# A change to a kernel

A Trainium2 kernel in raw Bass. Each change is traced through the code before it is run; then its result is given, and at the end why.

## The inputs

From the reference program:

~~~python
kernel_name = 'mk_seq_preln_d2_jaxref_r4_bf4af1'
~~~

The reference program's inputs, by name, type and shape:

~~~text
L0_attn_x: float32 [8, 512, 256]
L0_attn_W_in: float32 [256, 1024]
L0_attn_conv_k: float32 [4, 256, 512]
L0_attn_conv_b: float32 [512]
L0_attn_W_x: float32 [512, 96]
L0_attn_W_dt: float32 [64, 512]
L0_attn_b_dt: float32 [512]
L0_attn_A_log: float32 [512, 16]
L0_attn_D: float32 [512]
L0_attn_W_out: float32 [512, 256]
L0_ffn_ln1_w: float32 [256]
L0_ffn_ln1_b: float32 [256]
L0_ffn_ln2_w: float32 [256]
L0_ffn_ln2_b: float32 [256]
L0_ffn_conv_w: float32 [256, 1, 3]
L0_ffn_attn_w: float32 [256, 768]
L0_ffn_proj_w: float32 [256, 256]
L0_ffn_router_w: float32 [256, 4]
L0_ffn_expert_wv: float32 [4, 256, 2048]
L0_ffn_expert_proj: float32 [4, 1024, 256]
L1_attn_W_in: float32 [256, 1024]
L1_attn_conv_w: float32 [512, 1, 4]
L1_attn_ln_gamma: float32 [512]
L1_attn_ln_beta: float32 [512]
L1_attn_W_xproj: float32 [512, 33]
L1_attn_A_param: float32 [512, 16]
L1_attn_D: float32 [512]
L1_attn_W_out: float32 [512, 256]
L1_ffn_Wg: float32 [16, 256]
L1_ffn_bias_corr: float32 [16]
L1_ffn_W1: float32 [16, 128, 256]
L1_ffn_W2: float32 [16, 256, 128]
L1_ffn_Ws1: float32 [256, 256]
L1_ffn_Ws2: float32 [256, 256]
~~~

## The kernel

This version passes the check below. Parts that the changes do not touch are left out, as marked.

~~~python
from contextlib import ExitStack
import numpy as np
import concourse.bass as bass
from concourse import mybir
from concourse.alu_op_type import AluOpType as ALU
F32 = mybir.dt.float32
BF16 = mybir.dt.bfloat16
I32 = mybir.dt.int32
ACT = mybir.ActivationFunctionType
AX = mybir.AxisListType
NB = 8
T = 512
C = 256
LN_EXP = "natural_log_exp_and_others"
FLAT = "p a b -> p (a b)"
# ... lines 16 to 20 left out
        self.t, self.at, self.end = tensor, start, end
    def take(self, shape, dt=F32, parts=128):
        n = int(np.prod(shape))
        w = n if dt == F32 else (n + 1) // 2
        a = self.t[0:parts, self.at:self.at + w]
        self.at += w
        assert self.at <= self.end, (self.at, self.end)
        if dt != F32:
            a = a.bitcast(dt)
        if len(shape) == 2:
            a = a.rearrange("p (a b) -> p a b", b=shape[1])
        elif len(shape) == 3:
            a = a.rearrange("p (a b c) -> p a b c", b=shape[1], c=shape[2])
        return a
class Own:
    def __init__(self, sem):
        self.sem, self.n = sem, 0
    def tick(self):
        self.n += 1
        return self.sem, 1
    def now(self):
        return self.sem, self.n
class Turns:
    def __init__(self, bufs, sems, before=None):
        self.bufs, self.sems, self.n = bufs, sems, len(bufs)
        self.before = before or [0] * len(bufs)
    def buf(self, use):
        return self.bufs[use % self.n]
    def over(self, use):
        return self.sems[use % self.n], 1
    def done(self, use):
        return self.sems[use % self.n], use // self.n + 1 + self.before[use % self.n]
class Landings:
    def __init__(self, sems, before):
        self.sems, self.n, self.before = sems, len(sems), before
    def over(self, use):
        return self.sems[use % self.n], 16
    def done(self, use):
        return self.sems[use % self.n], 16 * (use // self.n + 1) + self.before[use % self.n]
def b3(ap, n, shape):
    return ap.unsqueeze(n).to_broadcast(shape)
class Machine:
# ... lines 63 to 68 left out
        self.banks = [PS[:, i, :] for i in range(8)]
        self.LO, self.MID, self.HI = 8960, 8960 + 8192, NF
        self.X = Arena(self.Z, 0, NF).take([32, 256])
        con = Arena(self.Z, 8192, 8192 + 768)
        self.ident = con.take([128])
        self.identb = con.take([128], BF16)
        self.maskb = con.take([128], BF16)
        self.vec = {}
        self.vv = con.take([NV])
        at = 0
# ... lines 79 to 84 left out
        self.posy = con.take([32]).bitcast(I32)
        self.R2 = Arena(self.Z, 8960, 8960 + 8192).take([32, 256])
        self.at, self.kept = None, {0: [], 1: []}
        self.own = {n: Own(self.sem(f"own_{n}")) for n in ("dve", "act", "pool")}
# ... lines 89 to 99 left out
    def sem(self, name):
        if self.at is None:
            return self.st.enter_context(self.nc.semaphore(name))
        kept = self.kept[self.at % 2]
        if self.taken == len(kept):
            kept.append(self.st.enter_context(self.nc.semaphore(name)))
        self.taken += 1
        return kept[self.taken - 1]
# ... lines 108 to 110 left out
        self.at, self.taken = n, 0
# ... lines 112 to 118 left out
    def ring(self, bufs, uses, at=0):
        n = len(bufs)
        before = self.free_n[at:at + n]
# ... lines 122 to 124 left out
    def landings(self, at, n, uses):
        before = self.land_n[at:at + n]
        for i in range(n):
            self.land_n[at + i] += 16 * len(range(i, uses, n))
        return Landings(self.land[at:at + n], before)
# ... lines 130 to 133 left out
        for sem in self.kept[n % 2]:
# ... lines 135 to 138 left out
        ins = e.bn_stats(s6[:, i, :], src(i))
# ... lines 140 to 142 left out
        ins = e.bn_aggr(mv[:, i, :], s6[:, i, :])
# ... lines 144 to 152 left out
        ins = e.tensor_scalar(dst(i), src(i), mv[:, i, 0:1], r[:, i:i + 1], ALU.subtract, ALU.mult)
# ... lines 154 to 156 left out
class StageA:
    def __init__(self, m):
        self.m = m
        ar = Arena(m.Z, m.LO, m.HI)
# ... lines 161 to 184 left out
        self.sums = [m.nc.dram_tensor(f"sums{q}", [128, 3, 512], F32, kind="Internal").ap() for q in range(4)]
        self.aa = [m.PS[:, 2 * f:2 * f + 2, :] for f in range(2)]
        self.turned = m.banks[4:6]
        self.scr = [m.nc.dram_tensor(f"rows_b{q}", [16, 512], F32, kind="Internal").ap() for q in range(2)]
# ... lines 189 to 217 left out
        if step[0] in ("conv", "step") and step[1] == 0:
# ... lines 219 to 227 left out
    def over(self, *step):
        n = self.RINGS[step[0]]
        return self.rings[n].done(self.uses[n][step])
# ... lines 231 to 294 left out
    def walk(self, **do):
        for what, *at in self.steps:
            if what in do:
                do[what](*at)
# ... lines 299 to 334 left out
        self.walk(spill=spill, fill=fill, recall=recall)
    def pe(self, e):
        K = 16 * NB
        m, s, ident = self.m, self.s, self.m.ident
# ... lines 339 to 440 left out
        def proj(b, j, q):
# ... lines 442 to 467 left out
        self.walk(win=win, tap=tap, flip=flip, lift=lift, conv=conv, mix=mix, mixc=mixc, side=side, step=step, turn=turn, back=back, proj=proj,
                  last_back=last_back, last_proj=last_proj)
    def act(self, e):
        K = 16 * NB
        m, s, own, vec = self.m, self.s, self.m.own["act"], self.m.vec
# ... lines 473 to 516 left out
        def silu(b):
# ... lines 518 to 570 left out
        self.walk(won=won, tapped=tapped, rstd=rstd, norm=norm, flipped=flipped, lifted=lifted, conved=conved, silu=silu, siluc=siluc, mixed=mixed, softh=softh,
                  stepped=stepped, soft=soft, drive=drive, turn=turn)
    def dve(self, e):
        K = 16 * NB
        m, s, own, vec = self.m, self.s, self.m.own["dve"], self.m.vec
# ... lines 576 to 686 left out
        self.walk(won=won, tapped=tapped, stats=stats, minus=minus, sided=sided, clip=clip, cliph=cliph, duh=duh, recur=recur, turn=turn, gate=gate,
                  back_to_x=back_to_x, join=join, last_gate=last_gate, last_x=last_x)
# ... lines 689 to 724 left out
        self.walk(du=du, fill=fill, add=add, odd=odd)
class Route:
    NE, REG, FILLS = 4, 33 * 128, 32
    AT = (0, 1, 2, 3, 5, 6, 8, 10, 17, 18, 20, 22, 24, 26)
    PIECES = len(AT)
    def __init__(self, m, ar, stage):
        self.m, self.b, NE = m, stage, self.NE
# ... lines 732 to 734 left out
        self.tab = ar.take([32 + 35 + 8 + 1])
        self.oh = ar.take([32, 4])
        self.ohb = ar.take([32, 4], BF16)
        self.run = ar.take([4])
        self.pos = ar.take([32])
        self.posi = ar.take([32]).bitcast(I32)
        self.rt = ar.take([4, 4])
        self.sb, self.nb = take_stats(ar), ar.take([4])
        self.lg, self.gt, self.eq = ar.take([4, 4]), ar.take([4, 4, 4]), ar.take([4, 4, 4])
        self.rows_n = m.nc.dram_tensor("rows_n", [NE * self.REG, 256], F32, kind="Internal").ap()
        self.s = {n: m.lasting("r_" + n) for n in (
            "d_r", "d_fill", "moments", "rstd", "nb", "nt", "prod", "ob", "posi", "d_rows")}
        self.nt, self.h2 = {}, {}
# ... lines 748 to 752 left out
    def pe_steps(self, e):
# ... lines 754 to 758 left out
        def route(b, p):
# ... lines 760 to 776 left out
            elif p == 8:
                o = bank("route", b, 8)
                e.wait_ge(s["ob"], b + 1)
                oh = self.ohb[:, 4 * b:4 * b + 4, :].rearrange(FLAT)
# ... lines 781 to 787 left out
    def act_steps(self, e):
        m, s, ring, uses, vec = self.m, self.s, self.b.ring, self.b.uses, self.m.vec
# ... lines 790 to 814 left out
        s, own = self.s, self.m.own["dve"]
# ... lines 816 to 820 left out
    def dve_steps(self, e):
        m, s, own, ring, uses = self.m, self.s, self.m.own["dve"], self.b.ring, self.b.uses
        lg, gt, eq, a, ebase = self.lg, self.gt, self.eq, self.rt, self.tab[:, 67:75]
        def route(b, p):
            o, shape = self.oh[:, 4 * b:4 * b + 4, :], [128, 4, 4, 4]
# ... lines 826 to 889 left out
class StageB:
# ... lines 891 to 906 left out
        ar = Arena(m.Z, m.MID, m.HI)
# ... lines 908 to 917 left out
        self.parts = [ar.take([3, 512], BF16) for _ in range(2)]
# ... lines 919 to 930 left out
        self.route = Route(m, ar, self)
        self.scr = [m.nc.dram_tensor(f"scr{i}", [128, 3, 512], BF16, kind="Internal").ap() for i in range(6)]
# ... lines 933 to 940 left out
        for step in self.steps + [("route", NB - 1, p) for p in range(Route.PIECES)]:
# ... lines 942 to 948 left out
        for step in self.uses:
# ... lines 950 to 956 left out
        for step in self.steps:
# ... lines 958 to 993 left out
    def walk(self, **do):
        for what, *at in self.steps:
            if what in do:
                do[what](*at)
# ... lines 998 to 1009 left out
    def sp(self, e):
# ... lines 1011 to 1027 left out
        def load(w):
            if w >= 2 * NB:
                return
            if w >= 3:
                e.wait_ge(s["st"], 20 * (w - 2))
            for which in range(2):
                e.wait_ge(self.d_scr[which], 16 * (w + 1))
                order = (0, 1, 0, 2, 0, 1, 2, 1) if which else (0, 0, 1, 0, 2, 1, 1, 2)
                for row, part in enumerate(order):
                    e.dma_start(self.stacks[which][w % 3][16 * row:16 * row + 16],
                                self.scr[w % 3 + 3 * which][:, part, :].rearrange("(h j) t -> j h t", j=16)).then_inc(
                                    self.d_stack[which][w % 3], 16)
        self.walk(low=low, load=load)
    def pe(self, e):
        m, s, ring, ident = self.m, self.s, self.ring, self.m.ident
# ... lines 1043 to 1090 left out
        def rows(g):
# ... lines 1092 to 1153 left out
        self.walk(flip=flip, heads=heads, swap=swap, values=values, most=most, rows=rows, weight=weight, pv=pv, back=back,
                  feature=feature, project=project, route=self.route.pe_steps(e))
    def act(self, e):
        m, s, ring, own, vec = self.m, self.s, self.ring, self.m.own["act"], self.m.vec
# ... lines 1158 to 1164 left out
        def flipped(b):
            e.wait_ge(s["hc"], b + 1)
            if b >= 4:
                e.wait_ge(*self.made["route", b - 4, 4, 1])
                e.wait_ge(self.route.s["d_rows"], 64 * (b - 3))
            for kb in range(2):
                r = self.uses["flip", b, kb]
                e.wait_ge(*self.made["flip", b, kb])
                e.activation(self.hp[:, kb, 2:514], ring.buf(r), ACT.Identity, bias=vec["ln1b"][:, kb:kb + 1],
                             scale=vec["ln1w"][:, kb:kb + 1]).then_inc(*ring.over(r))
        def high(b, j4):
            g = 4 * b + j4
            e.wait_ge(*ring.done(self.uses["swap", b, j4]))
            if g >= 2:
                e.wait_ge(self.d_scr[g % 2], 16 * (g // 2))
            e.activation(self.parts[g % 2][:, 0, :], self.kr[g % 2], ACT.Copy).then_inc(s["hi"], 1)
        def middle(b, j4):
            g = 4 * b + j4
            e.wait_ge(s["sub"], g + 1)
            e.activation(self.parts[g % 2][:, 1, :], self.kr[g % 2], ACT.Copy).then_inc(s["mid"], 1)
        def valued(b, i2):
# ... lines 1186 to 1189 left out
            e.activation(self.vt[b % 2][:, 2 * i2:2 * i2 + 2, :, 0:16],
                         ring.buf(r).rearrange("p (a h c) -> p a h c", a=2, c=16), ACT.Copy).then_inc(*ring.over(r))
        def rowed(g, p):
            r, x = self.end_use["rows", g], self.mp[g % 2]
            if p == 0:
                e.wait_ge(s["rows"], g + 1)
                if g >= 2:
                    e.wait_ge(s["st"], 20 * (g - 1))
                e.activation(x[0:8, :], self.end[0:8, :], ACT.Copy).then_inc(s["mhi"], 1)
            elif p == 2:
                e.wait_ge(s["end"], r + 1)
                e.activation(x[32:40, :], self.rest[32:40, :], ACT.Copy).then_inc(s["mmid"], 1)
# ... lines 1202 to 1210 left out
        def pved(q):
# ... lines 1212 to 1214 left out
            e.activation(self.yq, self.pvb, ACT.Copy).then_inc(s["yq"], 1)
        def featured(g):
# ... lines 1217 to 1222 left out
            e.activation(self.yf[:, g % 2, :], self.end, ACT.Copy).then_inc(s["end"], 1)
        self.walk(rstd=rstd, rstd2=rstd2, flipped=flipped, high=high, middle=middle, valued=valued, rowed=rowed, weight=weight,
                  pved=pved, featured=featured, route=self.route.act_steps(e))
    def dve(self, e):
        m, s, ring, own = self.m, self.s, self.ring, self.m.own["dve"]
# ... lines 1228 to 1236 left out
        def stats(b):
            dve_stats(e, own, lambda i: m.X[:, 4 * b + i, :], self.sb).then_inc(s["moments"], 1)
# ... lines 1239 to 1251 left out
        def taps(b, kb):
            w = m.vec["convw"]
            for k in range(2):
                e.wait_ge(*ring.done(self.uses["flip", b, k]))
# ... lines 1256 to 1264 left out
        def turned(b, j4):
            r = self.uses["heads", b, j4]
            if b or j4:
                e.wait_ge(*ring.done(self.uses["swap", b - (j4 == 0), (j4 - 1) % 4]))
# ... lines 1269 to 1272 left out
        def swapped(b, j4):
            g, r = 4 * b + j4, self.uses["swap", b, j4]
            e.wait_ge(*self.made["swap", b, j4])
            e.wait_ge(*ring.done(self.uses["heads", b, j4]))
# ... lines 1277 to 1279 left out
        def most(q, u):
            n, g = 10 * q + u, q // 2
            e.wait_ge(s["sc"], n + 1)
            if q % 2 == 0 and u == 0 and g >= 2:
                e.wait_ge(s["rows"], g - 1)
# ... lines 1285 to 1292 left out
        def rowed(g, p):
            x = self.mp[g % 2]
            if p == 1:
# ... lines 1296 to 1298 left out
                e.tensor_tensor(self.rest[32:40, :], self.end[0:8, :], x[0:8, :], ALU.subtract).then_inc(s["end"], 1)
            elif p == 3:
                e.wait_ge(s["mmid"], g + 1)
                e.tensor_tensor(x[64:72, :], self.rest[32:40, :], x[32:40, :], ALU.subtract).then_inc(s["mlow"], 1)
# ... lines 1303 to 1312 left out
        def projected(b, j):
            r = self.end_use["project", b, j]
            e.wait_ge(s["pj"], 2 * b + j + 1)
            rr = m.R2[:, 4 * b + 2 * j:4 * b + 2 * j + 2, :].rearrange(FLAT)
            e.tensor_tensor(rr, rr, self.end, ALU.add).then_inc(s["end"], 1)
        self.walk(consts=consts, stats=stats, norm=norm, stats2=stats2, norm2=norm2, taps=taps, turned=turned, swapped=swapped, most=most,
                  rowed=rowed, backed=backed, projected=projected, route=self.route.dve_steps(e))
    def pool(self, e):
# ... lines 1321 to 1323 left out
        for x in self.vt:
            e.memset(x[:, :, :, 16:32], 1.0)
        e.memset(self.hp[:, :, 0:2], 0.0).then_inc(s["hc"], 1)
        def rest(b, j4):
            g = 4 * b + j4
            r, p3 = self.kr[g % 2], self.parts[g % 2]
            e.wait_ge(s["hi"], g + 1)
            e.tensor_tensor(r, r, p3[:, 0, :], ALU.subtract).then_inc(s["sub"], 1)
        def low(b, j4):
            g = 4 * b + j4
            r, p3 = self.kr[g % 2], self.parts[g % 2]
            e.wait_ge(s["mid"], g + 1)
            e.tensor_tensor(p3[:, 2, :], r, p3[:, 1, :], ALU.subtract).then_inc(s["p3"], 1)
        def fill(i):
# ... lines 1338 to 1377 stand in the diff
                do[what](at)
    def sp(self, e):
        m, d, s = self.m, self.m.d, self.s
        def load(x):
            e.dma_start(self.wv[:, 4096 * x:4096 * (x + 1)].rearrange("p (k m) -> p k m", k=2),
                        d["L0_ffn_expert_wv"][x].rearrange("(k p) m -> p k m", p=128)).then_inc(self.d_cv, 16)
        for x in range(self.NE):
            load(x)
        e.wait_ge(s["ht"], 2)
# ... lines 1387 to 1547 stand in the diff
        for p in range(Route.PIECES):
            route(NB - 1, p)
        e.wait_ge(s["slot"], 1)
        e.wait_ge(self.route.s["d_rows"], 64 * NB)
# ... lines 1552 to 1559 stand in the diff
class StageD:
    def __init__(self, m, c):
        self.m, self.c = m, c
        ar = Arena(m.Z, m.LO, m.HI)
        self.An = ar.take([4, 512])
        self.wout = ar.take([4, 256])
        self.win = ar.take([2, 1024])
        self.wxp = ar.take([4, 33])
        self.rep = ar.take([4, 128])
        self.pick = ar.take([32])
        self.dcol = ar.take([4])
        self.sb, self.sb2 = take_stats(ar), take_stats(ar)
        self.pj = ar.take([4, 33])
# ... lines 1573 to 1577 left out
        self.nt = ar.take([4, 256])
# ... lines 1579 to 1586 left out
        self.wb, self.tb, self.ob = m.banks[0:2], m.banks[2], m.banks[3]
        self.steps = self.order()
        self.uses = {}
        for step in self.steps:
# ... lines 1591 to 1594 left out
        self.s = {n: m.sem("d_" + n) for n in (
# ... lines 1596 to 1642 left out
    def walk(self, **do):
        for what, *at in self.steps:
            if what in do:
                do[what](*at)
# ... lines 1647 to 1655 left out
    def pe(self, e):
        m, s, ring, ident = self.m, self.s, self.ring, self.m.ident
        def bank(*step):
            r = self.use(*step)
            if r >= 4:
                e.wait_ge(*ring.done(r - 4))
            return ring.buf(r)
        def flip(b, kb):
            e.wait_ge(s["nt"], b + 1)
# ... lines 1665 to 1668 left out
        def lift(b, c):
            if b == 0:
                e.wait_ge(s["d_w"], 64)
            for kb in range(2):
                e.wait_ge(*ring.done(self.use("flip", b, kb)))
# ... lines 1674 to 1683 left out
        def back(b, kb):
            for i in range(4):
                e.wait_ge(*ring.done(self.use("turnx", b, i)))
# ... lines 1687 to 1690 left out
        def xproj(b):
            for kb in range(4):
                e.wait_ge(*ring.done(self.use("back", b, kb)))
# ... lines 1694 to 1725 left out
        def proj(w):
# ... lines 1727 to 1732 left out
        self.walk(flip=flip, lift=lift, turnx=turnx, back=back, xproj=xproj, rep=rep, sum=sums, turnw=turnw,
                  proj=proj)
    def act(self, e):
        m, s, ring, own, vec = self.m, self.s, self.ring, self.m.own["act"], self.m.vec
# ... lines 1737 to 1757 left out
        def silu(b):
            e.wait_ge(s["conv"], 4 * b + 4)
            e.activation(self.xc, self.xc, ACT.Silu).then_inc(s["xc"], 1)
            for c in range(4, 8):
                e.wait_ge(*ring.done(self.use("lift", b, c)))
# ... lines 1763 to 1792 left out
        self.walk(decay=decay, rstd=rstd, flipped=flipped, lifted=lifted, silu=silu, rstd2=rstd2, xf=xf,
                  soft=soft, grow=grow, wout=wout)
    def dve(self, e):
        m, s, ring, own, vec = self.m, self.s, self.ring, self.m.own["dve"], self.m.vec
# ... lines 1797 to 1888 left out
        self.walk(consts=consts, bound=bound, stats=stats, lifted=lifted, taps=taps, stats2=stats2, xn=xn, pj=pj, clip=clip, scalars=scalars,
                  scale=scale, gate=gate, acc=acc)
# ... lines 1891 to 1928 left out
        self.walk(fetch=fetch, zx=zx, scale=scale, norm=norm)
class StageE:
    NE, R, CAP, NG = 16, 6, 6 * 512 + 256, 12
    NQ = 8 * R + 16
    NS = 2 * NQ
    ROW = 258
    SEQ = (0, 1, 2, 6, 3, 4, 5, 7)
    BEGIN = (0, 2, 4, 6, 10, 16, 22, 28)
# ... lines 1937 to 1940 left out
    def __init__(self, m):
        self.m = m
        R, NE = self.R, self.NE
        ar = Arena(m.Z, m.LO, m.HI)
# ... lines 1945 to 1953 left out
        self.tab = ar.take([45])
# ... lines 1955 to 1957 left out
        self.iota, self.ebase, self.t256, self.pcol = self.tab[:, 0:16], self.tab[:, 16:32], self.tab[:, 32:44], self.tab[:, 44:45]
# ... lines 1959 to 1965 left out
        self.nt = ar.take([4, 256])
# ... lines 1967 to 1973 left out
        self.oh, self.tmp = ar.take([16, 16]), ar.take([16, 16])
# ... lines 1975 to 1977 left out
        self.a, self.run = ar.take([4, 16]), ar.take([16])
# ... lines 1979 to 1982 left out
        self.cmp, self.tl, self.pre, self.c2, self.c3 = ar.take([16, 12]), ar.take([16]), ar.take([16]), ar.take([16]), ar.take([16])
        self.es, self.off, self.loc, self.col = ar.take([1]), ar.take([1]), ar.take([1]), ar.take([2])
        self.slot = ar.take([256]).bitcast(I32)
# ... lines 1986 to 1990 left out
        self.hs = [self.nf[q // 2][:, q % 2, :] for q in range(4)]
# ... lines 1992 to 1994 left out
        self.yo = [ar.take([512]) for _ in range(4)]
        self.up, self.down = m.banks[0:2], m.banks[2:6]
        self.ub, self.db, self.hb = [b[:, 0:256] for b in m.banks[0:3]], m.banks[3:6], m.banks[6:8]
# ... lines 1998 to 2007 left out
        self.first, self.last = self.order()
# ... lines 2009 to 2040 left out
    def order(self):
        first, work = [], self.dense(6)
        start, last = self.BEGIN[self.SEQ.index(6)] + 8, self.BEGIN[-1] + 8
# ... lines 2044 to 2055 left out
        for n, step in enumerate(self.dense(7)):
# ... lines 2057 to 2060 left out
    def walk(self, steps, do):
        for what, *at in steps:
            if what in do:
                do[what](*at)
# ... lines 2065 to 2129 left out
    def pe(self, e):
        m, s, ring, ident = self.m, self.s, self.ring, self.m.ident
# ... lines 2132 to 2151 left out
        def places(b):
# ... lines 2153 to 2156 left out
            oh = self.ohb.rearrange(FLAT)
# ... lines 2158 to 2200 left out
        expert = {}
# ... lines 2202 to 2213 left out
        def ups(q):
# ... lines 2215 to 2225 left out
        def downs(q):
            e.wait_ge(s["pm"], q + 1)
            if q >= 3:
                e.wait_ge(s["py"], q - 2)
            at = expert.pop(q)
            for h in range(2):
                ins = e.matmul(self.db[q % 3][:, 256 * h:256 * (h + 1)], self.hm[q % 4][:, 128 * h:128 * (h + 1)],
                               self.w2f[:, bass.ds(at, 256)], start=True, stop=True)
            ins.then_inc(s["pd"], 1)
        self.walk(self.pairs, {"heads": heads, "ups": ups, "downs": downs})
        self.walk(self.last, {"hidden": hidden, "down": down})
    def act(self, e):
        m, s, ring, own = self.m, self.s, self.ring, self.m.own["act"]
# ... lines 2239 to 2278 left out
        def ups(q):
            e.wait_ge(s["pu"], q + 1)
            e.activation(self.rp[q % 4], self.ub[q % 3], ACT.Relu).then_inc(s["pr"], 1)
        def downs(q):
            e.wait_ge(s["pd"], q + 1)
            if q >= 4:
                for c in (2 * q - 8, 2 * q - 7):
                    e.wait_ge(*self.scattered(c))
            for h in range(2):
                ins = e.activation(self.yo[q % 4][:, 256 * h:256 * (h + 1)], self.db[q % 3][:, 256 * h:256 * (h + 1)], ACT.Copy,
                                   scale=self.g[:, q % self.NG, h, 256:257])
            ins.then_inc(s["py"], 1)
# ... lines 2291 to 2293 left out
    def dve(self, e):
        m, s, ring, own = self.m, self.s, self.ring, self.m.own["dve"]
        f3 = "p a b c -> p (a b) c"
        R = self.R
# ... lines 2298 to 2306 left out
        def stats(b):
            if self.k(b):
                e.wait_ge(s["nt"], self.k(b))
            dve_stats(e, own, lambda i: m.X[:, 4 * b + i, :], self.sb).then_inc(s["moments"], 1)
# ... lines 2311 to 2316 left out
        def choose(b):
            sc, ms, gv, oh, tmp = self.sc, self.ms, self.gv, self.oh, self.tmp
            scf, gvf = sc.rearrange(FLAT), gv.rearrange(FLAT)
            e.wait_ge(*ring.done(self.uses["logits", b, 0]))
# ... lines 2321 to 2328 left out
            shape = [128, 4, 4, 4]
# ... lines 2330 to 2360 left out
            e.tensor_reduce(self.cw[b - 6], tmp.rearrange("p (i j) e -> p i e j", j=4), AX.X, ALU.add).then_inc(s["chosen"], 1)
        def spots(b):
# ... lines 2363 to 2366 left out
            e.tensor_tensor(self.run, self.run, o[:, 64:80], ALU.add).then_inc(*ring.over(r))
# ... lines 2368 to 2371 left out
        def table():
            e.wait_ge(*ring.done(self.uses["places", R - 1, 0]))
            e.tensor_copy(self.ends, self.run).then_inc(s["ends"], 1)
# ... lines 2375 to 2386 left out
            e.tensor_scalar(self.col[:, 0:1], self.es, 15.0, 256.0, ALU.min, ALU.mult).then_inc(s["flat"], 1)
            r = self.uses["turn"]
            e.wait_ge(s["prod"], r + 1)
            e.tensor_copy(self.slot[0:1, :], ring.buf(r)[0:1, 0:256]).then_inc(*ring.over(r))
            e.wait_ge(*ring.done(r))
            e.engine_nop().then_inc(s["slot"], 1)
        def down(b, x, i):
            u = self.dnx[b, x, i]
            e.wait_ge(s["dn"], u + 1)
# ... lines 2396 to 2408 left out
        def heads(q):
            e.wait_ge(s["ht"], q + 1)
# ... lines 2411 to 2414 left out
            e.tensor_copy(self.wq[q % 4], self.w1f[:, bass.ds(at, 256)]).then_inc(s["hs"], 1)
        def ups(q):
# ... lines 2417 to 2419 left out
            e.tensor_tensor(self.hm[q % 4], self.rp[q % 4], self.ub[q % 3], ALU.mult).then_inc(s["pm"], 1)
# ... lines 2421 to 2431 left out
    def pool(self, e):
        m, s, own = self.m, self.s, self.m.own["pool"]
# ... lines 2434 to 2445 left out
        def downs(q):
            e.wait_ge(s["py"], q + 1)
            for c in (2 * q, 2 * q + 1):
                if c >= 8:
                    e.wait_ge(*self.scattered(c - 8))
                e.indirect_dma_start(m.rows_z, bass.IndirectOffsetOnAxis(ap=self.gi[:, q % self.NG, c % 2, 257:258], axis=0),
                                     self.yo[q % 4][:, 256 * (c % 2):256 * (c % 2 + 1)], None).then_inc(self.d_y[c % 8], 16)
        self.walk(self.first, {"spread": spread})
        self.walk(self.pairs, {"downs": downs})
def program(nc, d, out_dram):
    st = ExitStack()
    with st:
# ... lines 2458 to 2462 left out
        with nc.Block() as block:
# ... lines 2464 to 2484 left out
            def _(e):
                for n, g in enumerate(stages):
# ... lines 2487 to 2490 left out
_RAW = ["L0_attn_x", "L0_attn_W_in", "L0_attn_conv_k", "L0_attn_W_x", "L0_attn_W_dt", "L0_attn_W_out",
        "L0_ffn_proj_w", "L0_ffn_router_w", "L0_ffn_expert_wv", "L0_ffn_expert_proj", "L1_attn_W_in",
        "L1_attn_W_xproj", "L1_attn_W_out"]
def _shape_constants():
    f = np.float32
    eye = np.eye(128, dtype=f)
    p = np.arange(128)
    mask = np.where(p[None, :] > p[:, None], f(-1e30), f(0)).astype(f)
    sel = np.zeros((96, 32, 128), f)
    for n in range(32):
        for r in range(3):
            sel[32 * r + n, n, :] = 1
    inv = (f(1.0) / f(10000.0) ** (np.arange(0, 16, 2, dtype=f) / f(16))).astype(f)
    fr = np.arange(512, dtype=f)[:, None] * inv[None, :]
    emb = np.concatenate([fr, fr], axis=1).astype(f)
    cos, sin = np.cos(emb).astype(f).T, np.sin(emb).astype(f).T
    sin = np.concatenate([sin[8:], -sin[:8]], axis=0)
    cos, sin = np.tile(cos, (8, 1)), np.tile(sin, (8, 1))
    rope = np.concatenate([cos * f(0.25), sin * f(0.25), cos, sin], axis=1)
    tri = np.broadcast_to((np.arange(16)[None, :] < np.arange(16)[:, None]).astype(f).reshape(1, 256), (128, 256))
# ... lines 2511 to 2518 stand in the diff
    tabe[:, 0:16] = np.arange(16)
    tabe[:, 16:32] = (6 * 512 + 256) * np.arange(16)
    tabe[:, 32:44] = 256 * np.arange(12)
    tabe[:, 44] = p
    at = np.arange(96)
    dest = (2048 * (at // 16) + 512 * (at // 4 % 4) + at % 4)[None, :] + 4 * p[:, None]
    pads = np.zeros((32, 128, 258), f)
    pads.view(np.int32)[:, :, 257] = 4 * 6 * 512 + np.arange(32 * 128).reshape(32, 128)
    return {"tabe": tabe, "dest": dest.astype(np.int32), "pads": pads, "upper": (p[:, None] < p[None, :]).astype(f), "tab": tab, "ident": eye, "mask": mask,
            "swap": np.ascontiguousarray(eye[p ^ 8]),
            "sel": sel.reshape(96, 4096), "rope": rope.astype(f),
            "tri": np.ascontiguousarray(tri)}, even[:, None], (1 - even)[:, None]
def _cols(v):
    v = np.asarray(v)
    v = v.reshape(v.shape[0] // 128, 128, -1)
    return np.ascontiguousarray(v.transpose(1, 0, 2)).reshape(128, -1)
def kernel(**inputs):
# ... lines 2536 to 2541 left out
    arrays["vecs"] = np.concatenate(
        [_cols(x["L0_attn_conv_b"]), _cols(x["L0_attn_b_dt"]), _cols(x["L0_attn_D"]), _cols(x["L0_attn_A_log"]),
         _cols(x["L0_ffn_ln1_w"]), _cols(x["L0_ffn_ln1_b"]), _cols(x["L0_ffn_ln2_w"]), _cols(x["L0_ffn_ln2_b"]),
         _cols(x["L0_ffn_conv_w"]), _cols(x["L1_attn_conv_w"]), _cols(x["L1_attn_ln_gamma"]),
         _cols(x["L1_attn_ln_beta"]), even, odd], axis=1)
# ... lines 2547 to 2565 left out
~~~

## The check

Each version is built for the chip and then run in the instruction-level simulator with its race detector on. The run must end, and the outputs must be finite and agree with the reference within bounds. A version can fail by a data race, a semaphore race, a deadlock, NaN or inf, wrong values, a read of memory that it has not written, or a refusal by the build. The simulator fills memory that was never written with NaN and refuses most reads of bytes that still belong to an earlier tile.

## Change 1, to the kernel above

~~~diff
--- before.py
+++ after.py
@@ -1338,40 +1338,50 @@
             self.route.fill(e, i)
         self.walk(rest=rest, low=low, fill=fill, route=self.route.pool_steps(e))
 class StageC:
-    NE, NS = 4, 35
+    NE, WIDE, NS = 4, 17, 19
     def __init__(self, m, route):
         self.m, self.route = m, route
-        NE, NS, posy = self.NE, self.NS, m.posy
-        self.posy, self.pos, self.oh, self.run, self.tab = posy, route.pos, route.oh, route.run, route.tab
+        NE, NS = self.NE, self.NS
+        self.posy, self.pos, self.oh, self.run, self.tab = m.posy, route.pos, route.oh, route.run, route.tab
         ar = Arena(m.Z, m.MID, m.HI - 1380)
         self.wv = ar.take([NE * 4096])
         self.we = ar.take([NE * 2048])
-        self.rt = ar.take([16])
-        self.cmp, self.tb = ar.take([4, NS]), ar.take([5])
-        self.es, self.loc, self.st0 = ar.take([NS]), ar.take([NS]), ar.take([NS])
+        self.cmp, self.ev, self.len, self.seg = ar.take([4, 32]), ar.take([4]), ar.take([8]), ar.take([9])
+        self.base, self.step = ar.take([8]), ar.take([8])
+        self.c2, self.c3 = ar.take([NS, 8]), ar.take([NS, 8])
+        self.es, self.at = ar.take([NS]), ar.take([2, NS])
         self.esi = ar.take([NS]).bitcast(I32)
-        self.start = ar.take([NS]).bitcast(I32)
+        self.start = ar.take([2 * NS]).bitcast(I32)
+        self.later, self.ohx = ar.take([4]), ar.take([32, 4])
+        self.ones8, self.thr, self.y = ar.take([8]), ar.take([32]), ar.take([32])
         self.nt, self.h2 = ar.take([4, 256]), ar.take([2, 512])
         route.nt[NB - 1], route.h2[NB - 1] = [self.nt[:, i, :] for i in range(4)], self.h2
-        self.gr = [ar.take([256]) for _ in range(4)]
-        self.hs = [ar.take([2, 128]) for _ in range(2)]
-        self.sg = [ar.take([2, 512]) for _ in range(2)]
-        self.af = [ar.take([8, 128]) for _ in range(2)]
-        self.yo = [ar.take([256]) for _ in range(3)]
-        self.gy = [self.af[j // 4].rearrange(FLAT)[:, 256 * (j % 4):256 * (j % 4) + 256] for j in range(8)]
+        both = self.h2.rearrange(FLAT), self.nt.rearrange(FLAT)
+        self.gr = [both[i // 4][:, 256 * (i % 4):256 * (i % 4) + 256] for i in range(8)]
+        self.hs = [ar.take([2, 256]) for _ in range(2)]
+        self.sg = [ar.take([8, 256]) for _ in range(2)]
+        self.yo = [ar.take([256]) for _ in range(4)]
+        self.gb, self.vb, self.hb, self.db = m.banks[0:2], m.banks[2:4], m.banks[4], m.banks[5:7]
         self.rows_n = route.rows_n
-        self.rows_y = m.nc.dram_tensor("rows_y", [NS * 128, 256], F32, kind="Internal").ap()
+        self.rows_y = m.nc.dram_tensor("rows_y", [NS * 256, 256], F32, kind="Internal").ap()
         self.s = {n: m.sem("c_" + n) for n in (
-            "slot", "posy", "ht", "hs", "up", "silu", "mul", "flp", "fa", "fv", "dn", "y")}
+            "slot", "posy", "ht", "hs", "up", "silu", "mul", "dn", "y")}
         self.d_cv, self.d_we = m.sem("c_d_cv"), m.sem("c_d_we")
-        self.d_rows = [m.sem(f"c_d_rows{i}") for i in range(3)]
-        self.d_gr = m.landings(0, 4, NS)
+        self.d_rows = [m.sem(f"c_d_rows{i}") for i in range(4)]
+        self.halves = [(c, h) for c in range(NS) for h in range(2 if c < self.WIDE else 1)]
+        self.nth = {ch: k for k, ch in enumerate(self.halves)}
+        self.d_gr = m.landings(0, 8, len(self.halves))
         self.slots = [("head", 0), ("head", 1)]
         for c in range(NS + 1):
-            for what, i in (("ups", c), ("rows", c + 4), ("head", c + 2), ("downs", c - 1),
-                            ("flips", c)):
+            for what, i in (("ups", c), ("rows", c + 4), ("head", c + 2), ("downs", c - 1)):
                 if 0 <= i < NS:
                     self.slots.append((what, i))
+    def parts(self, c):
+        return range(2 if c < self.WIDE else 1)
+    def width(self, c):
+        return 256 if c < self.WIDE else 128
+    def last(self, c):
+        return self.nth[c, self.parts(c)[-1]] + 1
     def walk(self, **do):
         for what, at in self.slots:
             if what in do:
@@ -1387,161 +1397,154 @@
         for x in range(self.NE):
             e.dma_start(self.we[:, 2048 * x:2048 * (x + 1)].rearrange("p (k m) -> p k m", k=8),
                         d["L0_ffn_expert_proj"][x].rearrange("(k p) m -> p k m", p=128)).then_inc(self.d_we, 16)
-        for c in range(self.NS):
-            e.wait_ge(s["y"], c + 1)
-            e.dma_start(self.rows_y[128 * c:128 * (c + 1)], self.yo[c % 3]).then_inc(self.d_rows[c % 3], 16)
-        for c in range(self.NS - 3, self.NS):
-            e.wait_ge(self.d_rows[c % 3], 16 * (c // 3 + 1))
+        for k, (c, h) in enumerate(self.halves):
+            e.wait_ge(s["y"], k + 1)
+            at = 256 * c + 128 * h
+            e.dma_start(self.rows_y[at:at + 128], self.yo[k % 4]).then_inc(self.d_rows[k % 4], 16)
+        for k in range(len(self.halves) - 4, len(self.halves)):
+            e.wait_ge(self.d_rows[k % 4], 16 * (k // 4 + 1))
     def pe(self, e):
         m, s, ident = self.m, self.s, self.m.ident
         route = self.route.pe_steps(e)
         for p in range(Route.PIECES):
             route(NB - 1, p)
-        ub, tb, hb, db = m.banks[0:4], m.banks[4:6], m.banks[6], m.banks[7]
         e.wait_ge(s["slot"], 1)
         expert = {}
         def head(c):
-            e.wait_ge(*self.d_gr.done(c))
             if c:
                 e.wait_ge(s["hs"], c)
-            for k in range(2):
-                ins = e.transpose(hb[:, k * 128:(k + 1) * 128], self.gr[c % 4][:, k * 128:(k + 1) * 128], ident)
+            for h in self.parts(c):
+                i = self.nth[c, h]
+                e.wait_ge(*self.d_gr.done(i))
+                for k in range(2):
+                    ins = e.transpose(self.hb[:, 256 * k + 128 * h:256 * k + 128 * h + 128],
+                                      self.gr[i % 8][:, k * 128:(k + 1) * 128], ident)
             ins.then_inc(s["ht"], 1)
         def ups(c):
             e.wait_ge(s["hs"], c + 1)
             if c == 0:
                 e.wait_ge(self.d_cv, 16 * self.NE)
             expert[c] = e.value_load(self.esi[0:1, c:c + 1], min_val=0, max_val=self.NE - 1)
-            for n in (0, 2, 1, 3):
+            w = self.width(c)
+            for j in range(4):
+                n = 4 * c + j
+                for value, o in enumerate((self.gb[j % 2], self.vb[j % 2])):
+                    if n >= 2:
+                        e.wait_ge(s["mul"] if value else s["silu"], n - 1)
+                    for i in range(2):
+                        for k in range(2):
+                            at = 2048 * k + 1024 * value + 128 * (2 * j + i)
+                            ins = e.matmul(o[:, w * i:w * i + w], self.wv[:, bass.ds(expert[c] * 4096 + at, 128)],
+                                           self.hs[c % 2][:, k, 0:w], start=k == 0, stop=k == 1)
+                    ins.then_inc(s["up"], 1)
+        def downs(c):
+            e.wait_ge(s["mul"], 4 * c + 4)
+            if c == 0:
+                e.wait_ge(self.d_we, 16 * self.NE)
+            for h in self.parts(c):
                 if c:
-                    e.wait_ge(s["silu"] if n < 2 else s["mul"], 2 * (c - 1) + n % 2 + 1)
-                for k in range(2):
-                    ins = e.matmul(ub[n], self.hs[c % 2][:, k, :],
-                                   self.wv[:, bass.ds(expert[c] * 4096 + (2048 * k + 512 * n), 512)],
-                                   start=k == 0, stop=k == 1)
-                ins.then_inc(s["up"], 1)
-        def flips(c):
-            for n in range(2):
-                if c:
-                    e.wait_ge(s["fv"] if n else s["fa"], c)
-                e.wait_ge(s["mul"], 2 * c + n + 1)
-                for j in range(4):
-                    ins = e.transpose(tb[n][:, j * 128:(j + 1) * 128], self.sg[c % 2][:, n, j * 128:(j + 1) * 128], ident)
-                ins.then_inc(s["flp"], 1)
-        def downs(c):
-            e.wait_ge(s["fa"], c + 1)
-            e.wait_ge(s["fv"], c + 1)
-            if c:
-                e.wait_ge(s["y"], c)
-            else:
-                e.wait_ge(self.d_we, 16 * self.NE)
-            for k in range(8):
-                ins = e.matmul(db[:, 0:256], self.af[c % 2][:, k, :],
-                               self.we[:, bass.ds(expert[c] * 2048 + 256 * k, 256)], start=k == 0, stop=k == 7)
-            ins.then_inc(s["dn"], 1)
-        self.walk(head=head, ups=ups, flips=flips, downs=downs)
+                    e.wait_ge(s["y"], self.nth[c - 1, h if c <= self.WIDE else 0] + 1)
+                for k in range(8):
+                    ins = e.matmul(self.db[h][:, 0:256], self.sg[c % 2][:, k, 128 * h:128 * h + 128],
+                                   self.we[:, bass.ds(expert[c] * 2048 + 256 * k, 256)], start=k == 0, stop=k == 7)
+                ins.then_inc(s["dn"], 1)
+        self.walk(head=head, ups=ups, downs=downs)
     def act(self, e):
         m, s = self.m, self.s
         route = self.route.act_steps(e)
         for p in range(Route.PIECES):
             route(NB - 1, p)
         e.preload_act_table_set("silu_and_others")
-        ub, tb, db = m.banks[0:4], m.banks[4:6], m.banks[7]
         e.wait_ge(s["slot"], 1)
         def ups(c):
-            for n in range(2):
-                e.wait_ge(s["up"], 4 * c + 2 * n + 1)
-                if c >= 2:
-                    e.wait_ge(s["flp"], 2 * (c - 1))
-                e.activation(self.sg[c % 2][:, n, :], ub[n], ACT.Silu).then_inc(s["silu"], 1)
-        def flips(c):
-            e.wait_ge(s["flp"], 2 * c + 1)
-            if c >= 2:
-                e.wait_ge(s["dn"], c - 1)
-            e.activation(self.af[c % 2][:, 0:4, :].rearrange(FLAT), tb[0], ACT.Copy).then_inc(s["fa"], 1)
+            w = self.width(c)
+            for j in range(4):
+                n = 4 * c + j
+                e.wait_ge(s["up"], 2 * n + 1)
+                if c >= 2 and j == 0:
+                    e.wait_ge(s["dn"], self.last(c - 2))
+                e.activation(self.sg[c % 2][:, 2 * j:2 * j + 2, 0:w],
+                             self.gb[j % 2][:, 0:2 * w].rearrange("p (a b) -> p a b", b=w), ACT.Silu).then_inc(s["silu"], 1)
         def downs(c):
-            e.wait_ge(s["dn"], c + 1)
-            if c >= 3:
-                e.wait_ge(self.d_rows[c % 3], 16 * (c // 3))
-            e.activation(self.yo[c % 3], db[:, 0:256], ACT.Copy).then_inc(s["y"], 1)
-        self.walk(ups=ups, flips=flips, downs=downs)
+            for h in self.parts(c):
+                i = self.nth[c, h]
+                e.wait_ge(s["dn"], i + 1)
+                if i >= 4:
+                    e.wait_ge(self.d_rows[i % 4], 16 * (i // 4))
+                e.activation(self.yo[i % 4], self.db[h][:, 0:256], ACT.Copy).then_inc(s["y"], 1)
+        self.walk(ups=ups, downs=downs)
     def dve(self, e):
-        m, s, own, vec, tab = self.m, self.s, self.m.own["dve"], self.m.vec, self.tab
-        t128, slots, ebase, pcol = tab[:, 0:32], tab[:, 32:67], tab[:, 67:75], tab[:, 75:76]
+        m, s, own, vec, tab, NS = self.m, self.s, self.m.own["dve"], self.m.vec, self.tab, self.NS
+        t128, slots, weigh, base8, pcol = tab[:, 0:32], tab[:, 32:32 + NS], tab[:, 52:60], tab[:, 67:75], tab[:, 75:76]
         route = self.route.dve_steps(e)
         for p in range(Route.PIECES):
             route(NB - 1, p)
-        cmp_, tb, es, loc, st0, rt, run = self.cmp, self.tb, self.es, self.loc, self.st0, self.rt, self.run
+        cmp_, ev, lens, seg, base, step_, c2, c3 = self.cmp, self.ev, self.len, self.seg, self.base, self.step, self.c2, self.c3
+        es, at, run, ohx, later = self.es, self.at, self.run, self.ohx, self.later
+        def then(ins):
+            ins.then_inc(*own.tick())
+            e.wait_ge(*own.now())
+        e.memset(seg, 0.0)
+        e.memset(step_, 0.0)
+        e.memset(self.ones8, 1.0)
         e.wait_ge(*self.route.run_set)
         e.wait_ge(self.route.s["posi"], NB)
-        for x in range(4):
-            e.tensor_scalar(cmp_[:, x, 0:32], t128, run[:, x:x + 1], None, ALU.is_lt)
-        e.memset(tb, 0.0).then_inc(*own.tick())
-        e.wait_ge(*own.now())
-        e.tensor_reduce(tb[:, 1:5], cmp_[:, :, 0:32], AX.X, ALU.add).then_inc(*own.tick())
-        e.wait_ge(*own.now())
-        for x in range(2, 5):
-            e.tensor_tensor(tb[:, x:x + 1], tb[:, x:x + 1], tb[:, x - 1:x], ALU.add).then_inc(*own.tick())
-            e.wait_ge(*own.now())
-        for x in range(1, 4):
-            ins = e.tensor_scalar(cmp_[:, x, :], slots, tb[:, x:x + 1], None, ALU.is_ge)
-        ins.then_inc(*own.tick())
-        e.wait_ge(*own.now())
-        e.tensor_tensor(es, cmp_[:, 1, :], cmp_[:, 2, :], ALU.add).then_inc(*own.tick())
-        e.wait_ge(*own.now())
-        e.tensor_tensor(es, es, cmp_[:, 3, :], ALU.add).then_inc(*own.tick())
-        e.wait_ge(*own.now())
+        halves = cmp_.rearrange("p x (t two) -> p x two t", two=2)
+        then(e.tensor_tensor(cmp_, b3(t128, 1, [128, 4, 32]), b3(run, 2, [128, 4, 32]), ALU.is_lt))
+        e.tensor_reduce(lens[:, 0:4], halves[:, :, 1, :], AX.X, ALU.add)
+        then(e.tensor_reduce(ev, halves[:, :, 0, :], AX.X, ALU.add))
+        then(e.tensor_tensor(lens[:, 4:8], ev, lens[:, 0:4], ALU.subtract))
+        then(e.tensor_tensor_scan(seg[:, 1:9], self.ones8, lens, 0.0, ALU.mult, ALU.add))
+        e.tensor_tensor(c2, b3(slots, 2, [128, NS, 8]), b3(seg[:, 0:8], 1, [128, NS, 8]), ALU.is_ge)
+        then(e.scalar_tensor_tensor(base, seg[:, 0:8], -256.0, base8, ALU.mult, ALU.add))
+        e.tensor_tensor(c3, c2, b3(weigh, 1, [128, NS, 8]), ALU.mult)
+        then(e.scalar_tensor_tensor(base[:, 4:8], lens[:, 0:4], 256.0, base[:, 4:8], ALU.mult, ALU.add))
+        e.tensor_reduce(es, c3, AX.X, ALU.add)
+        then(e.tensor_tensor(step_[:, 1:8], base[:, 1:8], base[:, 0:7], ALU.subtract))
         e.tensor_copy(self.esi, es)
-        e.tensor_copy(loc, slots).then_inc(*own.tick())
-        e.wait_ge(*own.now())
-        for x in range(1, 4):
-            e.tensor_tensor(rt[:, x:x + 1], tb[:, x:x + 1], tb[:, x - 1:x], ALU.subtract).then_inc(*own.tick())
-            e.wait_ge(*own.now())
-            e.tensor_scalar(st0, cmp_[:, x, :], rt[:, x:x + 1], None, ALU.mult).then_inc(*own.tick())
-            e.wait_ge(*own.now())
-            e.tensor_tensor(loc, loc, st0, ALU.subtract).then_inc(*own.tick())
-            e.wait_ge(*own.now())
-        e.tensor_scalar(loc, loc, 32.0, 128.0, ALU.min, ALU.mult)
-        e.tensor_scalar(st0, es, float(Route.REG), pcol, ALU.mult, ALU.add).then_inc(*own.tick())
-        e.wait_ge(*own.now())
-        e.tensor_tensor(loc, loc, st0, ALU.add).then_inc(*own.tick())
-        e.wait_ge(*own.now())
-        e.tensor_copy(self.start, loc).then_inc(s["slot"], 1)
-        e.tensor_scalar(rt[:, 0:4], tb[:, 0:4], 128.0, None, ALU.mult).then_inc(*own.tick())
-        e.wait_ge(*own.now())
-        e.tensor_tensor(rt[:, 0:4], rt[:, 0:4], ebase[:, 0:4], ALU.subtract).then_inc(*own.tick())
-        e.wait_ge(*own.now())
-        e.tensor_tensor(self.oh, self.oh, b3(rt[:, 0:4], 1, [128, 32, 4]), ALU.mult).then_inc(*own.tick())
-        e.wait_ge(*own.now())
-        e.tensor_reduce(st0[:, 0:32], self.oh, AX.X, ALU.add).then_inc(*own.tick())
-        e.wait_ge(*own.now())
-        e.tensor_tensor(st0[:, 0:32], st0[:, 0:32], self.pos, ALU.add).then_inc(*own.tick())
-        e.wait_ge(*own.now())
-        e.tensor_copy(self.posy, st0[:, 0:32]).then_inc(s["posy"], 1)
-        ub, tbk, hb = m.banks[0:4], m.banks[4:6], m.banks[6]
+        then(e.tensor_tensor(c2, c2, b3(step_, 1, [128, NS, 8]), ALU.mult))
+        then(e.tensor_reduce(at[:, 0, :], c2, AX.X, ALU.add))
+        then(e.scalar_tensor_tensor(at[:, 0, :], slots, 256.0, at[:, 0, :], ALU.mult, ALU.add))
+        then(e.tensor_scalar(at[:, 0, :], at[:, 0, :], float(4 * Route.REG - 256), pcol, ALU.min, ALU.add))
+        then(e.tensor_scalar(at[:, 1, :], at[:, 0, :], 128.0, None, ALU.add))
+        e.tensor_copy(self.start, at.rearrange(FLAT)).then_inc(s["slot"], 1)
+        pos, oh, thr, y = self.pos, self.oh, self.thr, self.y
+        shape = [128, 32, 4]
+        then(e.scalar_tensor_tensor(later, lens[:, 0:4], 256.0, base8[:, 0:4], ALU.mult, ALU.add))
+        then(e.tensor_tensor(ohx, oh, b3(later, 1, shape), ALU.mult))
+        then(e.tensor_reduce(thr, ohx, AX.X, ALU.add))
+        e.tensor_tensor(thr, pos, thr, ALU.is_ge)
+        then(e.tensor_tensor(ohx, oh, b3(base[:, 0:4], 1, shape), ALU.mult))
+        e.tensor_tensor(later, base[:, 0:4], base[:, 4:8], ALU.subtract)
+        then(e.tensor_reduce(y, ohx, AX.X, ALU.add))
+        e.tensor_tensor(y, pos, y, ALU.subtract)
+        then(e.tensor_tensor(ohx, oh, b3(later, 1, shape), ALU.mult))
+        then(e.tensor_reduce(pos, ohx, AX.X, ALU.add))
+        then(e.tensor_tensor(thr, thr, pos, ALU.mult))
+        then(e.tensor_tensor(y, y, thr, ALU.add))
+        e.tensor_copy(self.posy, y).then_inc(s["posy"], 1)
         def head(c):
+            w = self.width(c)
             e.wait_ge(s["ht"], c + 1)
             if c >= 2:
-                e.wait_ge(s["up"], 4 * (c - 1))
+                e.wait_ge(s["up"], 8 * (c - 1))
             for k in range(2):
-                ins = e.tensor_scalar(self.hs[c % 2][:, k, :], hb[:, k * 128:(k + 1) * 128], vec["ln2w"][:, k:k + 1],
+                ins = e.tensor_scalar(self.hs[c % 2][:, k, 0:w], self.hb[:, 256 * k:256 * k + w], vec["ln2w"][:, k:k + 1],
                                       vec["ln2b"][:, k:k + 1], ALU.mult, ALU.add)
             ins.then_inc(s["hs"], 1)
         def ups(c):
-            for n in range(2):
-                e.wait_ge(s["silu"], 2 * c + n + 1)
-                e.wait_ge(s["up"], 4 * c + 2 * n + 2)
-                x = self.sg[c % 2][:, n, :]
-                e.tensor_tensor(x, x, ub[2 + n], ALU.mult).then_inc(s["mul"], 1)
-            if c % 4 == 3 and c // 4 < NB:
-                b = c // 4
+            w = self.width(c)
+            for j in range(4):
+                n = 4 * c + j
+                e.wait_ge(s["silu"], n + 1)
+                e.wait_ge(s["up"], 2 * n + 2)
+                x = self.sg[c % 2][:, 2 * j:2 * j + 2, 0:w]
+                e.tensor_tensor(x, x, self.vb[j % 2][:, 0:2 * w].rearrange("p (a b) -> p a b", b=w), ALU.mult).then_inc(
+                    s["mul"], 1)
+            if c % 2 == 1 and c // 2 < NB:
+                b = c // 2
                 e.tensor_tensor(m.X[:, 4 * b:4 * b + 4, :], m.X[:, 4 * b:4 * b + 4, :], m.R2[:, 4 * b:4 * b + 4, :], ALU.add)
-        def flips(c):
-            e.wait_ge(s["flp"], 2 * c + 2)
-            if c >= 2:
-                e.wait_ge(s["dn"], c - 1)
-            e.tensor_copy(self.af[c % 2][:, 4:8, :].rearrange(FLAT), tbk[1]).then_inc(s["fv"], 1)
-        self.walk(head=head, ups=ups, flips=flips)
+        self.walk(head=head, ups=ups)
     def pool(self, e):
         m, s = self.m, self.s
         route = self.route.pool_steps(e)
@@ -1552,8 +1555,11 @@
         def rows(c):
             if c >= 4:
                 e.wait_ge(s["ht"], c - 3)
-            e.indirect_dma_start(self.gr[c % 4], None, self.rows_n,
-                                 bass.IndirectOffsetOnAxis(ap=self.start[:, c:c + 1], axis=0)).then_inc(*self.d_gr.over(c))
+            for h in self.parts(c):
+                i = self.nth[c, h]
+                e.indirect_dma_start(self.gr[i % 8], None, self.rows_n,
+                                     bass.IndirectOffsetOnAxis(ap=self.start[:, self.NS * h + c:self.NS * h + c + 1],
+                                                               axis=0)).then_inc(*self.d_gr.over(i))
         for c in range(4):
             rows(c)
         self.walk(rows=rows)
@@ -2511,8 +2517,10 @@
     even = ((p // 16) % 2 == 0).astype(f)
     tab = np.zeros((128, 108), f)
     tab[:, 0:32] = 128 * np.arange(32)
-    tab[:, 32:67] = np.arange(35)
-    tab[:, 67:71] = 4224 * np.arange(4)
+    tab[:, 32:51] = np.arange(19)
+    tab[:, 53:60] = 1
+    tab[:, 56] = -3
+    tab[:, 67:75] = 4224 * (np.arange(8) % 4)
     tab[:, 75] = p
     tab[:, 76:108] = 128 * np.arange(32)[None, :] + p[:, None]
     tabe = np.zeros((128, 45), f)
~~~

### Trace

1. The diff in order.
   - StageC constants: NS goes from 35 to 19, with WIDE=17.
   - Scratch: `rt`, `tb`, `loc`, `st0`, `af` and `gy` go. `seg`, `base`, `step`, `c2`, `c3`, `at`, `later`, `ohx`, `thr` and `y` come.
   - `gr` becomes 8 views of `h2` and `nt`. `hs` is [2,256], `sg` is [8,256], `yo` has 4 buffers.
   - Banks: gb 0-1, vb 2-3, hb 4, db 5-6. `rows_y` has 4864 rows. The fa, fv and flp semaphores go, `d_rows` has 4, and the landings are 8 for 36 halves.
   - SP stores per half. PE `head`, `ups` and `downs` are rewritten and `flips` is removed. ACT and DVE follow, and the DVE slot table is redone. Pool gathers per half.
   - Host `tab`: columns 32:51, 53:60, 56 and 67:75.

2. Space. Old words: 24576+16+140+5+105+70+2048+1024+512+2048+2048+768 = 33360. New: 24576+128+4+8+9+16+304+19+38+19+38+4+128+8+64+2048+1024+4096+1024 = 33555. Growth is 195 words, 780 bytes. The need is 17152+33555+1380 = 52087 words, 208348 bytes, against the Trainium skill's roughly 208 KiB usable (212992). The line setting NF is left out, so the assert in `take` cannot be decided here, but about 4,500 bytes remain below the ceiling.

3. Do 17 wide and 2 narrow slots hold every routing? With 4096 tokens, the sum of ceil(n/128) is at most 35. Let F be full pairs and O odd tiles, so 2F+O ≤ 35 and F ≤ 17. T=35 gives O=3,F=16 (19 slots) or O=1,F=17 (18). T=34 with O=4 gives F=15 (19). So full pairs never reach slots 17 and 18, and the total is at most 19.

4. Table values. `lens[0:4]` counts odd t with 128t < run, which is F per expert. `ev - lens` is 0 or 1. The scan `state*1+lens` fills seg[1:9], and seg[0] is 0 from the memset. Weigh is tab[52:60] = 0,1,1,1,-3,1,1,1, with prefix sums 0,1,2,3,0,1,2,3: the right expert. `base[x] = 4224e - 256 seg[x]`, plus 256F for x ≥ 4. Summing steps where slot ≥ seg[x] telescopes to base[x], as base[0]=0. An unused slot lands in x=7, expert 3, clamped to at most 16640; its last row is at most 16640+127+128 = 16895, inside 16896.

5. `posy`. A token with pos < 4224e+256F gets pos-base[e] = 256seg[e]+i. The others add base[e]-base[4+e], giving 256seg[4+e]+(i-256F). SP stores (c,h) at 256c+128h, which matches. Narrow content in a wide slot sits at h=0.

6. Are there same-engine reads without a wait on DVE? `then` waits on a tick, and earlier unticked instructions precede it in the strict FIFO queue.
   - c2 is unticked, then base is ticked, then c3 reads c2.
   - `es` and c3 precede the ticked `step_`; esi reads es after it.
   - `thr = pos>=thr` is followed by a ticked `ohx`, and thr is read only later.
   - `later` is rewritten after its reader has passed a tick, and is then used after another.
   - `y=pos-y` is unticked, the next op is ticked, and only then is pos overwritten.

   Each read has a `then` in between. The memsets now precede the run_set wait, but they touch only new scratch bytes. SP loads `wv` into the same arena with no wait, so ordering against stage B lies in left-out stage code.

7. Can a gather into h2 or nt overtake the route of batch 7? Pool waits `s["slot"],1` and `d_rows, 64 * NB`. The slot comes after DVE passed `posi, NB`, hence after the logits that read h2 and the transposes of nt; d_rows covers the DMAs that read nt. The hazard closes on those two waits.

8. Gather ring. rows(c) waits `ht ≥ c-3`. c=4: i=8,9 reuse 0,1 of head 0, ht ≥ 1. c=10: i=20,21 reuse 12,13 of head 6, ht ≥ 7. c=17: i=34 reuses 26 (slot 13), ht ≥ 14. c=18: i=35 reuses 27 (slot 13), ht ≥ 15. Each semaphore's previous landing was waited by that head, so no two gathers share one in flight. That `land` holds 8 entries is in left-out lines.

9. Is hb safe? Head(c) waits `hs ≥ c`, so the previous DVE read is over. Columns 256k+128h reach 511. DVE writes hs[c%2] after `up ≥ 8(c-1)`, which is all 8 increments of each of ups(0..c-2).

10. ups. At n=0,1 there is no wait. n=2 waits silu ≥ 1 and mul ≥ 1, so gb[0] and vb[0] were read. n=4 (c=1) needs 3, n=75 (c=18, j=3) needs 74. Up counts 2n+1 for the gate and 2n+2 for the value match the ACT and DVE waits. Within a bank, i=0 finishes k=0,1 before i=1's `start` clears the bits, so no partial sum is lost. Weight column 2048k+1024value+128(2j+i) gives feature chunk 2j+i, the k that `downs` uses. Each half's output has tokens on partitions, so flips are unnecessary.

11. sg and downs. ACT at c=2, j=0 waits dn ≥ last(0)=2; c=10 waits 18; c=18 waits last(16)=34. Downs waits `mul ≥ 4c+4`, and mul follows silu. db[h] waits y ≥ nth[c-1,h]+1: c=17 gives 33, c=18 gives nth[17,0]+1=35. yo[i%4] waits 16*(i//4), and SP ends with k=32..35 at 144. The removed af waits went with af.

12. Deadlock? PE runs head0, head1, ups0, head2, ups1, head3, downs0, ups2. DVE runs head0, head1, ups0, head2, ups1, head3. DVE head2 needs up ≥ 8, already issued by PE, and ht 3. PE head3 needs hs 3, from DVE head2. ACT ups(2) needs dn 2 from downs0, which PE reaches before ups2. At the tail, downs(18) needs mul 76 and y 35, and ACT runs downs(17) without needing dn 36. No cycle appears.

13. Does a wide slot holding one odd tile read unwritten rows? Its second half is at most tile 31 of that expert's region. The fill body is left out; the old tiles already needed padding at data-dependent ends, and 16896 rows divide exactly by FILLS=32. Nothing printed shows a hole.

14. Is the stationary operand `self.wv[:, bass.ds(...)]` legal? Formerly the runtime slice was the moving operand. StageE copies its slice to `wq` first, which raises doubt about build support. The Trainium skill does not forbid a register-held start there, and the FP32 shapes [128,128] by [128,w] are legal.

15. Other consumers. The X += R2 join runs at c=1,3,..,15, all eight batches. Route's `ebase` columns 4:8 change from 0 to offsets; the uses are left out, but run and oh are 4 wide. No printed StageD line uses `c.gy`.

16. Weighing: no fault follows from the printed lines. The riskiest new access is the gather into h2 and nt, closed by the slot and `d_rows, 64 * NB` waits. Residual doubt lies in NF, the landing count and the dynamic stationary operand. The forecast is that the version should pass.

Verdict before the run: it passes the check (chance of passing: 80 in 100).

### Result

The version was refused by the build.

~~~text
AssertionError: a register-held lhsT / LDWEIGHTS address is not supported with float32 operands
  line 2478, in _: g.pe(e)
  line 1451, in pe: self.walk(head=head, ups=ups, downs=downs)
  line 1388, in walk: do[what](at)
  line 1437, in ups: ins = e.matmul(o[:, w * i:w * i + w], self.wv[:, bass.ds(expert[c] * 4096 + at, 128)],
~~~

## Trying a fix

Step 14 raised the doubt that holds: the `ups` matmul passes `self.wv[:, bass.ds(expert[c] * 4096 + at, 128)]` as float32 lhsT, exactly the register-held address refused by the assertion. The step let it stand. The repair copies each expert's weights to fixed addresses, as StageE does through `wq`.

~~~diff
--- before.py
+++ after.py
@@ -1360,4 +1360,5 @@
         self.gr = [both[i // 4][:, 256 * (i % 4):256 * (i % 4) + 256] for i in range(8)]
         self.hs = [ar.take([2, 256]) for _ in range(2)]
+        self.wq = [m.R2.rearrange(FLAT)[:, 4096 * i:4096 * (i + 1)] for i in range(2)]
         self.sg = [ar.take([8, 256]) for _ in range(2)]
         self.yo = [ar.take([256]) for _ in range(4)]
@@ -1423,6 +1424,4 @@
         def ups(c):
             e.wait_ge(s["hs"], c + 1)
-            if c == 0:
-                e.wait_ge(self.d_cv, 16 * self.NE)
             expert[c] = e.value_load(self.esi[0:1, c:c + 1], min_val=0, max_val=self.NE - 1)
             w = self.width(c)
@@ -1435,5 +1434,5 @@
                         for k in range(2):
                             at = 2048 * k + 1024 * value + 128 * (2 * j + i)
-                            ins = e.matmul(o[:, w * i:w * i + w], self.wv[:, bass.ds(expert[c] * 4096 + at, 128)],
+                            ins = e.matmul(o[:, w * i:w * i + w], self.wq[c % 2][:, at:at + 128],
                                            self.hs[c % 2][:, k, 0:w], start=k == 0, stop=k == 1)
                     ins.then_inc(s["up"], 1)
@@ -1524,4 +1523,5 @@
         then(e.tensor_tensor(y, y, thr, ALU.add))
         e.tensor_copy(self.posy, y).then_inc(s["posy"], 1)
+        then(e.tensor_tensor(m.X, m.X, m.R2, ALU.add))
         def head(c):
             w = self.width(c)
@@ -1529,4 +1529,9 @@
             if c >= 2:
                 e.wait_ge(s["up"], 8 * (c - 1))
+            if c == 0:
+                e.wait_ge(s["slot"], 1)
+                e.wait_ge(self.d_cv, 16 * self.NE)
+            x = e.value_load(self.esi[0:1, c:c + 1], min_val=0, max_val=self.NE - 1)
+            e.tensor_copy(self.wq[c % 2], self.wv[:, bass.ds(x * 4096, 4096)])
             for k in range(2):
                 ins = e.tensor_scalar(self.hs[c % 2][:, k, 0:w], self.hb[:, 256 * k:256 * k + w], vec["ln2w"][:, k:k + 1],
@@ -1542,7 +1547,4 @@
                 e.tensor_tensor(x, x, self.vb[j % 2][:, 0:2 * w].rearrange("p (a b) -> p a b", b=w), ALU.mult).then_inc(
                     s["mul"], 1)
-            if c % 2 == 1 and c // 2 < NB:
-                b = c // 2
-                e.tensor_tensor(m.X[:, 4 * b:4 * b + 4, :], m.X[:, 4 * b:4 * b + 4, :], m.R2[:, 4 * b:4 * b + 4, :], ALU.add)
         self.walk(head=head, ups=ups)
     def pool(self, e):
~~~

Every `ups` lhsT address is now static. Joining R2 into X first frees 8192 words, exactly two 4096-word slices, so the arena does not grow. The wait `up` ≥ 8(c-1) protects reuse, and `hs` publishes each copy; `slot` and `d_cv` cover its sources. Risks are the DVE register load, the earlier join, left-out users of R2 and value errors that the refusal hid. They leave the forecast favourable. Chance of passing: 77 in 100.

The patched version passed the check.

The run confirms that the static lhsT builds and that the patched version passes; it was not run on a chip. The patch cures the fault and keeps the wide slots and the removal of `flips`. It gives up spreading the R2 join over the slots and adds 19 DVE copies of 4096 words. No run tested the early join or either added wait alone. No other printed matmul of StageC needs mending: `downs` has a static lhsT.

## Why change 1 failed

The build sets the deciding rule: a float32 stationary operand must not have its address in a register, whatever the semaphores do. Before the change, `self.hs[c % 2][:, k, :]` was stationary and the runtime slice of `wv` was the moving operand. Swapping the roles to drop `flips` lost that protection, while `downs` kept its runtime slice of `we` as the moving operand.

On a chip. The build refuses this version, so no program exists and nothing reaches a chip.

The trace in hindsight. Step 14 reached the right line and closed it wrongly: "The Trainium skill does not forbid a register-held start there". It took that as permission, although the build's own rule settles the point. StageC's old matmuls used the runtime slice only as the moving operand. StageE runs `e.tensor_copy(self.wq[q % 4], self.w1f[:, bass.ds(at, 256)])` on DVE, yet gives `self.w2f[:, bass.ds(at, 256)]` straight to a matmul as the moving operand. The step cited the copy without pursuing that contrast.

Step 10 gives a wrong reason for dropping `flips`: "Each half's output has tokens on partitions". With the weights stationary, the output of `ups` has features on partitions and tokens along the free dimension, which is the layout that `downs` needs for its lhsT.

A further place went unvisited. The 36 stores of 128 rows write 4608 of the 4864 rows of `rows_y`; rows 4480:4608 and 4736:4864 stay unwritten. The patched version leaves them so and passes. Step 13 considered only `rows_n`.

The space sum, slot counts and semaphore values recount correctly.

To carry over. When a change swaps the two matmul operands, check each for a register-held start and its dtype: the build refuses a register-held float32 stationary operand, while this kernel's float32 moving operand had one and built.
